# A change to a kernel

A Trainium2 kernel in raw Bass. Each change is traced through the code before it is run; then its result is given, and at the end why.

## The inputs

From the reference program:

~~~python
kernel_name = 'mk_adaln_d1_jaxref_r4_2e6611'
~~~

The reference program's inputs, by name, type and shape:

~~~text
L0_attn_x: float32 [16, 512, 256]
L0_attn_qkv_w: float32 [768, 256]
L0_attn_qkv_b: float32 [768]
L0_attn_proj_w: float32 [256, 256]
L0_attn_proj_b: float32 [256]
L0_ffn_gate_kernel: float32 [256, 16]
L0_ffn_gate_bias: float32 [16]
L0_ffn_w_gate: float32 [16, 256, 128]
L0_ffn_w_up: float32 [16, 256, 128]
L0_ffn_w_down: float32 [16, 128, 256]
L0_ffn_sw_gate: float32 [256, 256]
L0_ffn_sw_up: float32 [256, 256]
L0_ffn_sw_down: float32 [256, 256]
L0_c: float32 [16, 256]
L0_wmod: float32 [256, 1536]
~~~

## The kernel

This version passes the check below. Parts that the changes do not touch are left out, as marked.

~~~python
from contextlib import ExitStack
import numpy as np
import concourse.bass as bass
from concourse import mybir
F32 = mybir.dt.float32
F32R = mybir.dt.float32r
BF16 = mybir.dt.bfloat16
ALU = mybir.AluOpType
ACT = mybir.ActivationFunctionType
AX = mybir.AxisListType
P = 128
NB, N, C = 16, 512, 256
H, HD = 16, 16
HALF = HD // 2
E, M = 16, 128
SLOTS = E + 2
TT = N // P
CT = C // P
# ... lines 19 to 31 left out
SA, CA, GA, GPB, SB, CB, GB = range(0, 14, 2)
MODS = 14
PAIRS = H * TT // 2
RING = PAIRS + 2
TILES = H * TT
GRP = TILES // 4
LN_STEPS = 3 * TT + 1
ROPE_STEPS = 12
PART_STEPS = 8
NORM_STEPS = 4
# ... lines 42 to 49 stand in the diff
    with ctx:
        def sb(name, shape, dt=F32):
            return ctx.enter_context(nc.sbuf_tensor(name, shape, dt))
        def sem(name):
            return ctx.enter_context(nc.semaphore(name))
        wgu_hi = sb("wgu_hi", [P, SLOTS, 2, CT, M], F32R)
        wgu_lo = sb("wgu_lo", [P, SLOTS, 2, CT, M], BF16)
        wd_hi = sb("wd_hi", [P, SLOTS, C], F32R)
        wd_lo = sb("wd_lo", [P, SLOTS, C], BF16)
# ... lines 59 to 72 left out
        modB = sb("modB", [P, NB * MODS])
# ... lines 74 to 77 left out
        h1_hi = sb("h1_hi", [P, CT, N], F32R)
        h1_lo = sb("h1_lo", [P, CT, N], F32R)
# ... lines 80 to 82 left out
        xa = sb("xa", [P, TT, C])
        x2 = sb("x2", [P, TT, C])
        hf = sb("hf", [P, CT, N])
        h_hi = sb("h_hi", [P, CT, N], F32R)
        h_lo = sb("h_lo", [P, CT, N], F32R)
        cb = sb("cb", [P, 3, N])
        ff = sb("ff", [P, 2, N])
        in_hi = sb("in_hi", [P, N], F32R)
# ... lines 91 to 99 left out
        cd = nc.dram_tensor("combine_rows", [E, N], F32, kind="Internal").ap()
        S4 = ctx.enter_context(nc.psum_tensor("S4", [P, 4, N], F32))
        S = [S4[:, i, :] for i in range(4)]
        G = ctx.enter_context(nc.psum_tensor("G", [P, N], F32))
        U = ctx.enter_context(nc.psum_tensor("U", [P, N], F32))
        Y = [ctx.enter_context(nc.psum_tensor(f"Y{i}", [P, N], F32)) for i in range(2)]
        O = S[3]
# ... lines 107 to 132 left out
        c_raw = hf[:, 0, 0:CT * NB]
        c_tanh, c_silu = nrm[:, 0:CT * NB], nrm[:, CT * NB:2 * CT * NB]
        gate_mag, gate_sgn = nrm[:, 2 * CT * NB:2 * CT * NB + 2 * NB], nrm[:, 2 * CT * NB + 2 * NB:2 * CT * NB + 4 * NB]
        hft = hf[:, :, :].rearrange("p c n -> p (c n)").rearrange("p (t c) -> p t c", t=TT)
        stage = [x2[:, :, :].rearrange("p t c -> p (t c)"), ff[:, :, :].rearrange("p a n -> p (a n)")]
# ... lines 138 to 146 left out
        s_wlo = sem("s_wlo")
        s_xln = sem("s_xln")
        s_xres = sem("s_xres")
        s_ln1, s_ln2 = sem("s_ln1"), sem("s_ln2")
# ... lines 151 to 157 stand in the diff
        s_rope = sem("s_rope")
        s_pa = sem("s_pa")
        s_pp = sem("s_pp")
        s_stk = sem("s_stk")
        s_smx = sem("s_smx")
        s_rd = sem("s_rd")
# ... lines 164 to 176 left out
        s_ct = sem("s_ct")
        s_ce = sem("s_ce")
        s_cdw = sem("s_cdw")
        s_cb = [sem(f"s_cb{i}") for i in range(3)]
        cb_uses = [len(range(i, E, 3)) for i in range(3)]
        s_g, s_u = sem("s_g"), sem("s_u")
        s_fa = sem("s_fa")
        s_fd = sem("s_fd")
        s_fp = sem("s_fp")
        s_dn = sem("s_dn")
        s_ye = sem("s_ye")
        s_yt = sem("s_yt")
        s_ya = sem("s_ya")
        s_out = sem("s_out")
        s_x2 = sem("s_x2")
        def later(b):
            return not isinstance(b, int) or b > 0
# ... lines 194 to 198 left out
        ring_of, groups_of = {}, {}
        start = 0
        for e, items in enumerate(MAX_ITEMS):
            ring_of[e] = ring[start:start + items]
            start += items
        assert start == len(ring) == RING
        start = 0
        for e, groups in EXP_GROUPS.items():
            groups_of[e] = list(range(start, start + groups))
            start += groups
        assert start == GRP
        rows_slot = [next(e for e in ring_of if ("rows", k) in ring_of[e]) for k in range(2)]
        block = ctx.enter_context(nc.Block())
        @block.sync
        def _(sp):
            def load_cb(f, x):
                if x < 3:
                    last = max(k for k in range(E) if k % 3 == x)
                    if later(f):
                        sp.wait_ge(s_fp, 2 * SLOTS * (f - 1) + 2 * (SHARED + last) + 1)
                else:
                    sp.wait_ge(s_fp, 2 * SLOTS * f + 2 * (SHARED + x - 3) + 1)
                sp.dma_start(cb[:, x % 3, :], cd[x, :].partition_broadcast(P)).then_inc(s_cb[x % 3], 16)
            def shift_rows(b, half):
                sp.wait_ge(s_rd, RING * b + ring_at[("rows", half)] + 1)
                for part in range(SHIFT_ROWS):
                    dst = qs[ROWS + part:ROWS + part + 1, half * 8:half * 8 + 8, :] \
                        .rearrange("o h n -> o (h n)").rearrange("o (r q) -> o r q", q=P)
                    sp.dma_start(dst, mT[:, half, part, :]).then_inc(s_mrow[half], 16)
            def stack(n, t):
                for r in range(2):
                    sp.wait_ge(s_pp, PART_STEPS * n + 4 * t + 3 + r)
                    for g in range(GROUPS):
# ... lines 232 to 234 left out
                        sp.dma_start(dst, src).then_inc(s_stk, 16)
            def load_x_ln(b, first):
                if first:
                    sp.wait_ge(s_ht1, 2)
                else:
                    sp.wait_ge(s_x2, 16 * b)
                    sp.nop(nofuse=True)
                sp.dma_start(xa[:, :, :], x_t[b + 1]).then_inc(s_xln, 16)
            def load_x_res(b, last):
                if last:
                    sp.wait_ge(s_x2, 16 * b)
                    sp.nop(nofuse=True)
                else:
                    sp.wait_ge(s_ht1, 2 * b + 4)
# ... lines 249 to 255 stand in the diff
                if first:
                    sp.wait_ge(s_wlo, 2 * SLOTS)
                else:
                    sp.wait_ge(s_out, 16 * b)
                    sp.nop(nofuse=True)
                sp.wait_ge(s_rs, 2 * b + 2)
                sp.dma_start(x2[:, :, :], xa[:, :, :]).then_inc(s_x2, 16)
            def combine_rows(b):
                sp.wait_ge(s_ce, b + 1)
                sp.nop(nofuse=True)
                for i in range(3):
                    if later(b):
                        sp.wait_ge(s_cb[i], 16 * cb_uses[i] * b)
                        sp.nop(nofuse=True)
                sp.dma_start(cd, nrm[0:E, :]).then_inc(s_cdw, 16)
                sp.wait_ge(s_cdw, 16 * b + 16)
                sp.nop(nofuse=True)
                for x in range(3):
# ... lines 274 to 280 stand in the diff
                        shift_rows(b, 1)
                    if first:
                        if e >= 2:
                            sp.wait_ge(s_wlo, 2 * (e - 1))
# ... lines 285 to 302 stand in the diff
            for dst, src in ((c_raw.rearrange("p (c b) -> p c b", c=CT), cT.rearrange("(c p) b -> p c b", p=P)),
                             (ident[:, :], ident_in), (cos_s[:, :], cosT), (sin_s[:, :], sinT),
                             (gk_s[:, :, :], gk.rearrange("(c p) e -> p c e", p=P)),
# ... lines 306 to 309 left out
                sp.dma_start(dst, src).then_inc(s_const, 16)
            stack(0, 0)
            stack(0, 1)
            iteration(0, first=True)
            with sp.Fori(1, NB - 1) as b:
                iteration(b)
            iteration(NB - 1, last=True)
            for x in range(3, E):
                load_cb(NB - 1, x)
            store(NB - 1)
            sp.wait_ge(s_out, 16 * NB)
        @block.gpsimd
        def _(pool):
            def combine(f, e):
                pool.wait_ge(s_fd, 2 * SLOTS * f + 2 * e + 1)
                if e < SHARED:
                    pool.nop(nofuse=True)
                    pool.tensor_scalar(ff[:, e % 2, :], ff[:, e % 2, :], 0.5, None,
                                       ALU.mult).then_inc(s_fp, 1)
                else:
                    x = e - SHARED
                    pool.wait_ge(s_cb[x % 3], 16 * cb_uses[x % 3] * f + 16 * (x // 3 + 1))
                    pool.tensor_tensor(ff[:, e % 2, :], ff[:, e % 2, :], cb[:, x % 3, :],
# ... lines 333 to 339 stand in the diff
            def remainders(n, t, which):
                for r in range(2):
                    k = PART_STEPS * n + 4 * t + 2 * which + r
                    pool.wait_ge(s_pa, k + 1)
                    dst = rope_a[r] if which == 0 else parts[t][:, 2, r, :]
                    pool.tensor_tensor(dst, rope_a[r], parts[t][:, which, r, :], ALU.subtract).then_inc(s_pp, 1)
# ... lines 346 to 351 stand in the diff
                pool.tensor_tensor(wgu_lo[:, e, :, :, :].rearrange("p a c m -> p (a c m)"), st[:, 0:512],
                                   wgu_hi[:, e, :, :, :].rearrange("p a c m -> p (a c m)").bitcast(F32),
                                   ALU.subtract).then_inc(s_wlo, 1)
                pool.wait_ge(s_whi, 2 * e + 2)
                pool.tensor_tensor(wd_lo[:, e, :], st[:, 512:768],
# ... lines 357 to 383 stand in the diff
                remainders(0, t, 0)
                remainders(0, t, 1)
            iteration(0, first=True)
# ... lines 387 to 393 stand in the diff
        def _(act):
            def mod(b, k):
# ... lines 396 to 407 stand in the diff
                for j in range(4):
                    s = 4 * g + j
                    act.wait_ge(s_st, TILES * b + s + 1)
                    if j == 0 and g >= 2:
                        act.wait_ge(s_pv, GRP * b + g - 1)
                    act.activation(pt[:, g % 2, j, :], S[s % 3], ACT.Exp, scale=SM_SCALE).then_inc(s_ex, 1)
            def h_evac(n, banks, s_ht, s_he, scale, bias):
                for c in range(CT):
                    act.wait_ge(s_ht, 2 * n + 2)
                    act.activation(hf[:, c, :], banks[c], ACT.Identity, scale=mod(n, scale + c),
                                   bias=mod(n, bias + c)).then_inc(s_he, 1)
            def part_copies(n, t, which):
                for r in range(2):
# ... lines 421 to 424 left out
                    act.activation(parts[t][:, which, r, :], rope_a[r], ACT.Copy).then_inc(s_pa, 1)
            def proj_evac(b):
                for c in range(CT):
                    act.wait_ge(s_pj, 2 * b + c + 1)
                    act.activation(hf[:, c, :], S[2 + c], ACT.Identity, scale=mod(b, GA + c),
                                   bias=mod(b, GPB + c)).then_inc(s_ae, 1)
            def logits_copy(b):
                act.wait_ge(s_lg, 2 * b + 1)
                act.copy(nrm[0:E, :], S[2][0:E, :]).then_inc(s_la, 1)
            def router_tanh(b):
                act.wait_ge(s_lg, 2 * b + 2)
                if later(b):
                    act.wait_ge(s_rt, RT_STEPS * b)
                act.activation(rv[:, :, :].rearrange("p t e -> p (t e)"), S[3][:, 0:TT * E], ACT.Tanh,
                               scale=0.5).then_inc(s_la, 1)
            def combine_copy(f):
                act.wait_ge(s_ct, f + 1)
# ... lines 442 to 450 stand in the diff
                act.activation(wgu_hi[:, e, :, :, :].rearrange("p a c m -> p (a c m)"), st[:, 0:512],
                               ACT.Copy).then_inc(s_whi, 1)
# ... lines 453 to 492 stand in the diff
            h_evac(0, S[0:2], s_ht1, s_he1, CA, SA)
            for t in range(2):
                part_copies(0, t, 0)
                part_copies(0, t, 1)
            iteration(0, first=True)
# ... lines 498 to 507 stand in the diff
        def _(pe):
            def split_mm(out_ap, w_hi, w_lo, x_hi, x_lo, first, last):
# ... lines 510 to 526 stand in the diff
                                  h_hi[:, c, :], h_lo[:, c, :], c == 0, c == CT - 1)
                mm.then_inc(s_u, 1)
            def down(f, e, halves=range(CT)):
                for c in halves:
                    if c == 0:
                        pe.wait_ge(s_fa, 2 * SLOTS * f + 2 * e + 2)
                        pe.wait_ge(s_fp, 2 * SLOTS * f + 2 * e + 2)
                    mm = split_mm(Y[c][:, :], wd_hi[:, e, c * P:(c + 1) * P], wd_lo[:, e, c * P:(c + 1) * P],
                                  in_hi[:, :], in_lo[:, :], e == 0, e == SLOTS - 1)
                    if c == CT - 1:
                        mm.then_inc(s_dn, 1)
            def max_item(b, item):
                kind, k = item
                i = ring_at[item]
                banks = (S[0], S[1]) if i % 2 == 0 else (S[2], S[3])
                if i >= 2:
                    pe.wait_ge(s_rd, RING * b + i - 1)
                elif i == 0:
                    pe.wait_ge(s_stk, 16 * STACK_DMAS * (b + 1))
# ... lines 546 to 551 stand in the diff
                        mm = pe.matmul(banks[j], qs[0:ROWS, h, q * P:(q + 1) * P], ks[0:ROWS, h, :],
                                       start=True, stop=True)
                    mm.then_inc(s_smx, 1)
                else:
                    pe.wait_ge(s_mm, 4 * b + 2 * k + 2)
                    for part in range(2):
# ... lines 558 to 564 stand in the diff
                    pe.wait_ge(s_rd, RING * (b + 1))
                if quad == 2 and kt == 0:
                    pe.wait_ge(s_mrow[1], 32 * b + 32)
                for j in range(4):
# ... lines 569 to 576 stand in the diff
                        times_v(b, g - 1, range(j - 1, j + 1))
            def times_v(b, g, heads=range(4)):
# ... lines 579 to 588 left out
            def h_transposes(src, banks, s_ht):
                for c in range(CT):
                    for t in range(TT):
                        mm = pe.transpose(banks[c][:, t * P:(t + 1) * P], src[:, t, c * P:(c + 1) * P], ident[:, :])
                    mm.then_inc(s_ht, 1)
            def qk(n, t):
                if t == 0:
                    pe.wait_ge(s_hs1, 4 * n + 4)
                else:
                    pe.wait_ge(s_rope, ROPE_STEPS * n + 6)
                for r in range(2):
                    col = (2 * t + r) * P
                    for c in range(CT):
                        mm = split_mm(S[r], wqkv_hi[:, c, col:col + P], wqkv_lo[:, c, col:col + P],
                                      h1_hi[:, c, :], h1_lo[:, c, :], c == 0, c == CT - 1)
                    mm.then_inc(s_qk, 1)
            def v_proj(n):
                pe.wait_ge(s_rope, ROPE_STEPS * n + 12)
                for t in range(TT):
                    o = S[t // 2][:, (t % 2) * C:(t % 2 + 1) * C]
                    tok = slice(t * P, (t + 1) * P)
                    for c in range(CT):
                        pe.matmul(o, h1_hi[:, c, tok], wqkv_hi[:, c, 2 * C:], start=(c == 0), stop=False)
                        pe.matmul(o, h1_lo[:, c, tok], wqkv_hi[:, c, 2 * C:], start=False, stop=False)
                        mm = pe.matmul(o, upper(h1_hi[:, c, tok]), wqkv_lo[:, c, 2 * C:],
# ... lines 614 to 616 left out
            def projection(b):
                pe.wait_ge(s_nm, NORM_STEPS * Q4 * (b + 1))
                for c in range(CT):
                    for quad in range(Q4):
                        mm = pe.matmul(S[2 + c], pw_s[:, quad, c * P:(c + 1) * P], on[:, quad, :],
                                       start=(quad == 0), stop=(quad == Q4 - 1))
                    mm.then_inc(s_pj, 1)
            def back_transposes(src, s_t):
                for t in range(TT):
                    for c in range(CT):
                        o = (t % 2) * C + c * P
                        mm = pe.transpose(S[2 + t // 2][:, o:o + P], src[:, c, t * P:(t + 1) * P], ident[:, :])
                    if t % 2:
                        mm.then_inc(s_t, 1)
            def logits(b):
                pe.wait_ge(s_he2, 2 * b + 2)
                for c in range(CT):
                    mm = pe.matmul(S[2][0:E, :], gk_s[:, c, :], hf[:, c, :], start=(c == 0), stop=(c == CT - 1))
                mm.then_inc(s_lg, 1)
            def logit_transposes(b):
                pe.wait_ge(s_la, 2 * b + 1)
                pe.nop(nofuse=True)
                for t in range(TT):
                    mm = pe.transpose(S[3][:, t * E:(t + 1) * E], nrm[0:E, t * P:(t + 1) * P], ident[0:E, 0:E])
                mm.then_inc(s_lg, 1)
            def combine_transposes(f):
                pe.wait_ge(s_rt, RT_STEPS * (f + 1))
                for t in range(TT):
                    mm = pe.transpose(S[0][0:E, t * P:(t + 1) * P], comb[:, t, :], ident[:, :])
# ... lines 646 to 710 stand in the diff
                for c in range(CT):
                    mm = pe.matmul(S[2][:, k * NB:(k + 1) * NB], wmod_v[:, c, k * P:(k + 1) * P],
                                   c_silu[:, c * NB:(c + 1) * NB], start=(c == 0), stop=(c == CT - 1))
            mm.then_inc(s_modp, 1)
            pe.wait_ge(s_ln1, LN_STEPS)
            h_transposes(xa, S[0:2], s_ht1)
# ... lines 717 to 720 left out
            iteration(0, first=True)
            with pe.Fori(1, NB - 1) as b:
# ... lines 723 to 735 stand in the diff
        def _(dve):
            def gated(f, e):
                dve.wait_ge(s_fa, 2 * SLOTS * f + 2 * e + 1)
                dve.scalar_tensor_tensor(ff[:, e % 2, :], ff[:, e % 2, :], 1.0, G[:, :], ALU.add,
                                         ALU.mult).then_inc(s_fd, 1)
            def times_up(f, e):
                dve.wait_ge(s_u, SLOTS * f + e + 1)
                dve.wait_ge(s_fp, 2 * SLOTS * f + 2 * e + 1)
                dve.tensor_tensor(ff[:, e % 2, :], ff[:, e % 2, :], U[:, :], ALU.mult).then_inc(s_fd, 1)
            def max_item(b, item):
                kind, k = item
                i = ring_at[item]
                lo = 0 if i % 2 == 0 else 2
                dve.wait_ge(s_smx, RING * b + i + 1)
                if kind == "rows":
                    src = S[lo].bitcast(BF16)[0:32, 0:2 * P]
                    dve.tensor_copy(mT[:, k, :, :].rearrange("r a q -> r (a q)"), src).then_inc(s_rd, 1)
                    return
                dve.tensor_reduce(mx[:, 2 * k:2 * k + 2], S4[:, lo:lo + 2, :], AX.X, ALU.max,
                                  negate=True).then_inc(s_rd, 1)
                if k in (PAIRS // 2 - 1, PAIRS - 1):
                    half = k // (PAIRS // 2)
                    m = mx[:, 32 * half:32 * half + 32]
                    dve.wait_ge(s_rd, RING * b + i + 1)
                    dve.tensor_copy(m12[:, half, 0, :], m).then_inc(s_mm, 1)
                    dve.wait_ge(s_mm, 4 * b + 2 * half + 1)
                    dve.tensor_tensor(m12[:, half, 1, :], m, m12[:, half, 0, :], ALU.subtract).then_inc(s_mm, 1)
            def norm(b, quad):
# ... lines 764 to 767 left out
                elif later(b):
# ... lines 769 to 780 left out
            def ln_stats(n, st, mv, ve, s_ln):
                for t in range(TT):
                    dve.bn_stats(st[:, t, :], xa[:, t, :]).then_inc(s_ln, 1)
                for t in range(TT):
                    dve.wait_ge(s_ln, LN_STEPS * n + TT)
                    dve.nop(nofuse=True)
                    dve.bn_aggr(mv[:, t, :], st[:, t, :]).then_inc(s_ln, 1)
                dve.wait_ge(s_ln, LN_STEPS * n + 2 * TT)
                dve.tensor_scalar(ve[:, :], mv[:, :, 1], LN_EPS, None, ALU.add).then_inc(s_ln, 1)
            def ln_rows(n, dst, mv, r, s_ln, s_r):
                dve.wait_ge(s_r, n + 1)
# ... lines 792 to 805 stand in the diff
                for r in range(2):
                    c0, c1, op = ((cos_s, sin_s, ALU.subtract), (sin_s, cos_s, ALU.add))[r]
# ... lines 808 to 810 left out
                    dve.scalar_tensor_tensor(rope_a[r], S[0], b0, c0[:, :], ALU.add,
# ... lines 812 to 815 left out
                    elif later(n):
                        dve.wait_ge(s_nm, NORM_STEPS * Q4 * n)
                    dve.scalar_tensor_tensor(rope_b, S[1], b1, c1[:, :], ALU.add,
# ... lines 819 to 822 left out
            def v_bias(n):
                for t in range(TT):
                    dve.wait_ge(s_v, 2 * n + t // 2 + 1)
                    dve.tensor_tensor(v_heads[t][:, :, 0:HD],
                                      S[t // 2][:, (t % 2) * C:(t % 2 + 1) * C].rearrange("p (h d) -> p h d", h=H),
                                      vb_s[:, :].rearrange("p (h d) -> p h d", h=H), ALU.add).then_inc(s_vb, 1)
            def add_y(f):
                x2f = x2[:, :, :].rearrange("p t c -> p (t c)")
                dve.wait_ge(s_x2, 16 * f + 16)
                for i in range(2):
                    dve.wait_ge(s_yt, 2 * f + i + 1)
                    dve.tensor_tensor(x2f[:, i * N:(i + 1) * N], S[2 + i], x2f[:, i * N:(i + 1) * N],
                                      ALU.add).then_inc(s_ya, 1)
            def residual(b):
                xaf = xa[:, :, :].rearrange("p t c -> p (t c)")
                dve.wait_ge(s_xres, 16 * b + 16)
                for i in range(2):
                    dve.wait_ge(s_at, 2 * b + i + 1)
                    dve.tensor_tensor(xaf[:, i * N:(i + 1) * N], S[2 + i], xaf[:, i * N:(i + 1) * N],
                                      ALU.add).then_inc(s_rs, 1)
            def router(b):
                done = 0
                def step(ins):
# ... lines 846 to 849 left out
                    dve.nop(nofuse=True)
# ... lines 851 to 858 left out
                top, mid, low, gs, rank = (rs_[:, i, :] for i in range(5))
# ... lines 860 to 863 left out
                step(dve.tensor_tensor(gs, top, mid, ALU.add))
                gs3 = gs.rearrange("p (t g) -> p t g", g=4)
# ... lines 866 to 892 left out
                                              rsum[:, 2, :].unsqueeze(2).broadcast_to([P, TT, E]),
                                              ALU.mult, ALU.mult))
# ... lines 895 to 901 stand in the diff
                    late = [g // 4 - 1 for g in gs[1:] if g % 4 == 0]
                    if not first:
# ... lines 904 to 918 stand in the diff
                    if not first:
                        times_up(f, e)
                    for item in items[2:]:
                        max_item(b, item)
# ... lines 923 to 944 stand in the diff
                ins.then_inc(s_pre, 1)
                pre[0] += 1
# ... lines 947 to 958 left out
            ln_stats(0, st1, mv1, ve1, s_ln1)
            ln_rows(0, xa, mv1, rstd1, s_ln1, s_rstd1)
            dve.wait_ge(s_wq, 16)
            step(dve.tensor_copy(wqkv_hi[:, :, :], wqkv_v))
            step(dve.tensor_tensor(wqkv_lo[:, :, :], wqkv_v, wqkv_hi[:, :, :].bitcast(F32), ALU.subtract))
            dve.wait_ge(s_modp, 1)
            mp = S[2][:, 0:6 * CT * NB].rearrange("p (k b) -> p b k", b=NB)
            tab = modB[:, :].rearrange("p (b k) -> p b k", k=MODS)
            for chunk, (dst, plus) in enumerate(((SA, 0.0), (CA, 1.0), (GA, 0.0), (SB, 0.0), (CB, 1.0), (GB, 0.0))):
                step(dve.tensor_scalar(tab[:, :, dst:dst + 2], mp[:, :, 2 * chunk:2 * chunk + 2], plus, None,
                                       ALU.add))
            for dst in (GA, GB):
# ... lines 971 to 975 left out
                step(dve.tensor_scalar(sgn, sgn, 1.0, None, ALU.subtract))
                step(dve.tensor_tensor(g, mag, sgn, ALU.mult))
# ... lines 978 to 984 stand in the diff
            iteration(0, first=True)
# ... lines 986 to 992 stand in the diff
SILU_STEPS = 7
PRE_STEPS = SILU_STEPS + 2 + 6 + 10 + 1
def layouts(a):
# ... lines 996 to 1004 left out
    gate = np.concatenate([cols(a["L0_ffn_sw_gate"]), a["L0_ffn_w_gate"]])
    up = np.concatenate([cols(a["L0_ffn_sw_up"]), a["L0_ffn_w_up"]])
    gu = np.stack([gate, up], 1).reshape(SLOTS, 2, CT, P, M).transpose(0, 3, 1, 2, 4).reshape(SLOTS, P, 4 * M)
    down = np.concatenate([a["L0_ffn_sw_down"].reshape(2, M, C), a["L0_ffn_w_down"]])
# ... lines 1009 to 1011 left out
    return {
# ... lines 1013 to 1015 left out
        "gb": a["L0_ffn_gate_bias"], "wffn": np.concatenate([gu, down], axis=2),
        "cosT": np.cos(freqs), "sinT": np.sin(freqs), "ident_in": np.eye(P, dtype=f32), "tri_in": tri,
    }
def kernel(**inputs):
# ... lines 1020 to 1024 left out
    out = nc.dram_tensor("out", (NB, N, C), F32, kind="ExternalOutput").ap()
# ... lines 1026 to 1028 left out
~~~

## The check

Each version is built for the chip and then run in the instruction-level simulator with its race detector on. The run must end, and the outputs must be finite and agree with the reference within bounds. A version can fail by a data race, a semaphore race, a deadlock, NaN or inf, wrong values, a read of memory that it has not written, or a refusal by the build. The simulator fills memory that was never written with NaN and refuses most reads of bytes that still belong to an earlier tile. The race detector takes semaphore waits and drains, with what follows from them, as order. Queue order serves between TensorE's matmuls and transposes, except in the row-tile case below; on another engine it does not order a compute instruction's write after an earlier compute instruction's read, whatever the distance. It also counts as data races, when nothing orders them, two engines on one PSUM bank and 32-partition quadrant, reads included; two matmuls from different row tiles of one tiling mode into one bank and quadrant; and two Pool instructions in which different Q7 cores both read or both write the same 16 partitions, the cores being counted from each operand's start partition. A wait on an engine's compute instruction covers its earlier compute instructions. Most reads of SBUF or PSUM bytes last written under another tensor's name are refused, padding included.

## Change 1, to the kernel above

~~~diff
--- before.py
+++ after.py
@@ -42,8 +42,11 @@
 RT_STEPS = 32
 STACK_DMAS = 2 * 2 * GROUPS
 SHARED = SLOTS - E
-MAX_ITEMS = (0, 5, 5, 4, 4, 4, 4, 4, 4)
-EXP_GROUPS = {9: 4, 10: 3, 11: 3, 12: 3, 13: 3}
+MAX_ITEMS = (0, 5, 5, 5, 5, 5, 5, 4)
+EXP_GROUPS = {8: 4, 9: 3, 10: 3, 11: 3, 12: 3}
+LOAD_X = 3
+LN1_STATS, LN1_ROWS, LN1_TURN, LN1_SPLIT = 9, 10, 11, 12
+TAIL = 13
 VW = HD + 1
 def build(nc, x, cT, wmod, wqkv, qkb, vb, pw, pb, gk, gb, wffn, cosT, sinT, ident_in, tri_in, out):
     ctx = ExitStack()
@@ -151,7 +154,8 @@
         s_rstd1, s_rstd2 = sem("s_rstd1"), sem("s_rstd2")
         s_ht1, s_ht2 = sem("s_ht1"), sem("s_ht2")
         s_he1, s_he2 = sem("s_he1"), sem("s_he2")
-        s_hs1, s_hs2 = sem("s_hs1"), sem("s_hs2")
+        s_hs1 = sem("s_hs1")
+        s_hh2, s_hs2 = sem("s_hh2"), sem("s_hs2")
         s_qk = sem("s_qk")
         s_v = sem("s_v")
         s_vb = sem("s_vb")
@@ -249,7 +253,7 @@
                     sp.nop(nofuse=True)
                 sp.dma_start(xa[:, :, :], x_t[b]).then_inc(s_xres, 16)
             def store(f):
-                sp.wait_ge(s_ya, 2 * f + 2)
+                sp.wait_ge(s_ya, 2 * f + 4)
                 sp.nop(nofuse=True)
                 sp.dma_start(out_t[f], x2[:, :, :]).then_inc(s_out, 16)
             def keep_residual(b, first):
@@ -274,7 +278,7 @@
                     load_cb(b, x)
             def iteration(b, first=False, last=False):
                 f = b - 1
-                for e in range(SLOTS):
+                for e in range(0 if first else 1, SLOTS):
                     if e == rows_slot[0] + 1:
                         shift_rows(b, 0)
                     if e == rows_slot[1] + 1:
@@ -285,18 +289,18 @@
                         sp.dma_start(stage[e % 2][:, 0:768], wffn[e]).then_inc(s_stage[e % 2], 16)
                     elif 3 <= e + 1 < E:
                         load_cb(f, e + 1)
-                    if e == 3 and not last:
+                    if e == LOAD_X and not last:
                         load_x_ln(b, first)
-                    if e == rows_slot[1] + 1:
+                    if e == LN1_TURN:
                         load_x_res(b, last)
-                    if e == 14 and not last:
+                    if e == TAIL and not last:
                         stack(b + 1, 0)
-                    if e == 16 and not last:
+                    if e == TAIL + 2 and not last:
                         stack(b + 1, 1)
+                combine_rows(b)
                 if not first:
                     store(f)
                 keep_residual(b, first)
-                combine_rows(b)
             sp.dma_start(xa[:, :, :], x_t[0]).then_inc(s_xln, 16)
             sp.dma_start(wqkv_v, wqkv.rearrange("(c p) n -> p c n", p=P)).then_inc(s_wq, 16)
             sp.dma_start(wmod_v, wmod.rearrange("(c p) n -> p c n", p=P)).then_inc(s_wmod, 16)
@@ -333,7 +337,7 @@
                                        ALU.mult).then_inc(s_fp, 1)
             def in_low(f, e):
                 pool.wait_ge(s_fa, 2 * SLOTS * f + 2 * e + 2)
-                if e:
+                if e or later(f):
                     pool.wait_ge(s_dn, SLOTS * f + e)
                 pool.tensor_tensor(in_lo[:, :], ff[:, e % 2, :], in_hi[:, :].bitcast(F32),
                                    ALU.subtract).then_inc(s_fp, 1)
@@ -346,6 +350,11 @@
             def rstd(n, s_ln, ve, r, s_r):
                 pool.wait_ge(s_ln, LN_STEPS * n + 2 * TT + 1)
                 pool.tensor_tensor(r[:, :], ve[:, :], mhalf[:, :], ALU.pow).then_inc(s_r, 1)
+            def h_low(b):
+                for c in range(CT):
+                    pool.wait_ge(s_hh2, 2 * b + c + 1)
+                    pool.tensor_tensor(h_lo[:, c, :], hf[:, c, :], h_hi[:, c, :].bitcast(F32),
+                                       ALU.subtract).then_inc(s_hs2, 1)
             def weights_lo(e):
                 pool.wait_ge(s_whi, 2 * e + 1)
                 st = stage[e % 2]
@@ -357,27 +366,31 @@
                                    wd_hi[:, e, :].bitcast(F32), ALU.subtract).then_inc(s_wlo, 1)
             def iteration(b, first=False, last=False):
                 f = b - 1
-                for e in range(SLOTS):
+                for e in range(0 if first else 1, SLOTS):
                     if first:
                         weights_lo(e)
-                    else:
+                    if e == SLOTS - 1:
+                        h_low(b)
+                    if not first:
                         combine(f, e)
                     if not last:
-                        if e == 7:
+                        if e == LN1_ROWS:
                             rstd(b + 1, s_ln1, ve1, rstd1, s_rstd1)
-                        if e == 14:
+                        if e == TAIL:
                             remainders(b + 1, 0, 0)
-                        if e == 16:
+                        if e == TAIL + 2:
                             remainders(b + 1, 1, 1)
                     if not first:
                         in_low(f, e)
                     if not last:
-                        if e == 14:
+                        if e == TAIL:
                             remainders(b + 1, 0, 1)
-                        if e == 15:
+                        if e == TAIL + 1:
                             remainders(b + 1, 1, 0)
-                    if e == 15:
+                    if e == TAIL + 1:
                         rstd(b, s_ln2, ve2, rstd2, s_rstd2)
+                combine(b, 0)
+                in_low(b, 0)
             pool.wait_ge(s_pre, 1)
             rstd(0, s_ln1, ve1, rstd1, s_rstd1)
             for t in range(2):
@@ -387,7 +400,7 @@
             with pool.Fori(1, NB - 1) as b:
                 iteration(b)
             iteration(NB - 1, last=True)
-            for e in range(SLOTS):
+            for e in range(1, SLOTS):
                 combine(NB - 1, e)
                 in_low(NB - 1, e)
         @block.scalar
@@ -396,12 +409,12 @@
                 return modB[:, bass.ds(b * MODS + k, 1)]
             def gate_tanh(f, e):
                 act.wait_ge(s_g, SLOTS * f + e + 1)
-                if e >= 2:
+                if e >= 2 or later(f):
                     act.wait_ge(s_fp, 2 * SLOTS * f + 2 * e - 2)
                 act.activation(ff[:, e % 2, :], G[:, :], ACT.Tanh, scale=0.5).then_inc(s_fa, 1)
             def in_high(f, e):
                 act.wait_ge(s_fd, 2 * SLOTS * f + 2 * e + 2)
-                if e:
+                if e or later(f):
                     act.wait_ge(s_dn, SLOTS * f + e)
                 act.activation(in_hi[:, :], ff[:, e % 2, :], ACT.Copy).then_inc(s_fa, 1)
             def exp_group(b, g):
@@ -442,9 +455,14 @@
                 act.copy(nrm[0:E, :], S[0][0:E, :]).then_inc(s_ce, 1)
             def y_evac(f):
                 act.wait_ge(s_dn, SLOTS * (f + 1))
-                act.wait_ge(s_fp, 2 * SLOTS * (f + 1))
-                for c in range(CT):
-                    act.activation(ff[:, c, :], Y[c][:, :], ACT.Copy, scale=mod(f, GB + c)).then_inc(s_ye, 1)
+                for c in range(CT):
+                    act.activation(hf[:, c, :], Y[c][:, :], ACT.Copy, scale=mod(f, GB + c)).then_inc(s_ye, 1)
+            def h_high(b, first):
+                act.wait_ge(s_he2, 2 * b + 2)
+                if not first:
+                    act.wait_ge(s_u, SLOTS * b)
+                for c in range(CT):
+                    act.activation(h_hi[:, c, :], hf[:, c, :], ACT.Copy).then_inc(s_hh2, 1)
             def weights_hi(e):
                 act.wait_ge(s_stage[e % 2], 16 * (e // 2 + 1))
                 st = stage[e % 2]
@@ -453,40 +471,46 @@
                 act.activation(wd_hi[:, e, :], st[:, 512:768], ACT.Copy).then_inc(s_whi, 1)
             def iteration(b, first=False, last=False):
                 f = b - 1
-                for e in range(SLOTS):
-                    if e == 9 and not last:
-                        h_evac(b + 1, S[0:2], s_ht1, s_he1, CA, SA)
+                for e in range(0 if first else 1, SLOTS):
+                    if e == LN1_TURN and not last:
+                        h_evac(b + 1, (G[:, :], U[:, :]), s_ht1, s_he1, CA, SA)
+                    gs = groups_of.get(e, [])
+                    if e == LN1_TURN:
+                        for g in gs[0:1]:
+                            exp_group(b, g)
                     if first:
                         weights_hi(e)
                     else:
                         gate_tanh(f, e)
-                        if e == 0:
-                            combine_copy(f)
-                    gs = groups_of.get(e, [])
-                    for g in gs[0:3]:
+                    for g in gs[1:3] if e == LN1_TURN else gs[0:3]:
                         exp_group(b, g)
-                    if e == 14 and not last:
+                    if e == TAIL and not last:
                         part_copies(b + 1, 0, 0)
-                    if e == 16 and not last:
+                    if e == TAIL + 2 and not last:
                         part_copies(b + 1, 1, 1)
-                    if e == 17:
+                    if e == TAIL + 3:
                         logits_copy(b)
+                    if e == SLOTS - 1:
+                        h_high(b, first)
+                        combine_copy(b)
+                        gate_tanh(b, 0)
                     if not first:
                         in_high(f, e)
                     for g in gs[3:]:
                         exp_group(b, g)
-                    if e == 14:
+                    if e == TAIL:
                         if not last:
                             part_copies(b + 1, 0, 1)
                         proj_evac(b)
-                    if e == 15 and not last:
+                    if e == TAIL + 1 and not last:
                         part_copies(b + 1, 1, 0)
-                    if e == 16:
+                    if e == TAIL + 2:
                         h_evac(b, S[2:4], s_ht2, s_he2, CB, SB)
-                    if e == 17:
+                    if e == TAIL + 3:
                         router_tanh(b)
                 if not first:
                     y_evac(f)
+                in_high(b, 0)
             act.wait_ge(s_const, 16 * CONST_DMAS)
             act.activation(c_tanh, c_raw, ACT.Tanh, scale=0.5).then_inc(s_cact, 1)
             act.wait_ge(s_pre, PRE_STEPS)
@@ -498,10 +522,8 @@
             with act.Fori(1, NB - 1) as b:
                 iteration(b)
             iteration(NB - 1, last=True)
-            for e in range(SLOTS):
+            for e in range(1, SLOTS):
                 gate_tanh(NB - 1, e)
-                if e == 0:
-                    combine_copy(NB - 1)
                 in_high(NB - 1, e)
             y_evac(NB - 1)
         @block.tensor
@@ -510,17 +532,19 @@
                 pe.matmul(out_ap, w_hi, x_hi, start=first, stop=False)
                 pe.matmul(out_ap, w_hi, x_lo, start=False, stop=False)
                 return pe.matmul(out_ap, w_lo, upper(x_hi), start=False, stop=last)
-            def gate(f, e):
-                if e:
+            def gate(f, e, turned=False):
+                if e == 0:
+                    pe.wait_ge(s_hs2, 2 * f + 2)
+                if e or later(f):
                     pe.wait_ge(s_fd, 2 * SLOTS * f + 2 * e - 1)
-                else:
-                    pe.wait_ge(s_hs2, 4 * f + 4)
+                if e == LN1_TURN and turned:
+                    pe.wait_ge(s_he1, 2 * f + 6)
                 for c in range(CT):
                     mm = split_mm(G[:, :], wgu_hi[:, e, 0, c, :], wgu_lo[:, e, 0, c, :],
                                   h_hi[:, c, :], h_lo[:, c, :], c == 0, c == CT - 1)
                 mm.then_inc(s_g, 1)
             def up(f, e):
-                if e:
+                if e or later(f):
                     pe.wait_ge(s_fd, 2 * SLOTS * f + 2 * e)
                 for c in range(CT):
                     mm = split_mm(U[:, :], wgu_hi[:, e, 1, c, :], wgu_lo[:, e, 1, c, :],
@@ -546,6 +570,8 @@
                     pe.wait_ge(s_vb, TT * (b + 1))
                     if later(b):
                         pe.wait_ge(s_ce, b)
+                elif later(b):
+                    pe.wait_ge(s_ya, 2 * b)
                 if kind == "pair":
                     for j in range(2):
                         h, q = divmod(2 * k + j, TT)
@@ -558,7 +584,7 @@
                         mm = pe.transpose(banks[0].bitcast(BF16)[0:32, part * P:(part + 1) * P],
                                           m12[:, k, part, :], ident_b[:, :])
                     mm.then_inc(s_smx, 1)
-            def scores_times_v(b, g, last):
+            def scores_times_v(b, g):
                 quad, kt = divmod(g, TT)
                 if g == 0:
                     pe.wait_ge(s_mrow[0], 32 * b + 32)
@@ -569,8 +595,6 @@
                     s, h = 4 * g + j, 4 * quad + j
                     if s >= 3:
                         pe.wait_ge(s_ex, TILES * b + s - 2)
-                    elif s < 2 and not last:
-                        pe.wait_ge(s_he1, 2 * b + s + 3)
                     pe.matmul(S[s % 3], ks[0:ROWS + SHIFT_ROWS, h, kt * P:(kt + 1) * P],
                               qs[0:ROWS + SHIFT_ROWS, h, :], start=True, stop=True).then_inc(s_st, 1)
                     if g and j % 2:
@@ -646,65 +670,69 @@
                 mm.then_inc(s_ct, 1)
             def iteration(b, first=False, last=False):
                 f = b - 1
-                for e in range(SLOTS):
+                for e in range(0 if first else 1, SLOTS):
                     items = ring_of.get(e, [])
                     gs = groups_of.get(e, [])
+                    if e == LN1_TURN and not last:
+                        pe.wait_ge(s_ln1, LN_STEPS * (b + 2))
+                        if not first:
+                            pe.wait_ge(s_fd, 2 * SLOTS * f + 2 * e)
+                        h_transposes(xa, (G[:, :], U[:, :]), s_ht1)
+                        for g in gs[0:1]:
+                            scores_times_v(b, g)
                     if not first:
-                        gate(f, e)
+                        gate(f, e, turned=not last)
                     for item in items[0:2]:
                         max_item(b, item)
-                    for g in gs[0:1]:
-                        scores_times_v(b, g, last)
-                    if e == 14:
+                    if e != LN1_TURN or last:
+                        for g in gs[0:1]:
+                            scores_times_v(b, g)
+                    if e == TAIL:
                         times_v(b, GRP - 1)
                         if not last:
                             qk(b + 1, 0)
-                    if e == 15 and not last:
+                    if e == TAIL + 1 and not last:
                         qk(b + 1, 1)
-                    if e == 16 and not last:
+                    if e == TAIL + 2 and not last:
                         v_proj(b + 1)
+                    if e == TAIL + 3:
+                        logits(b)
                     if not first:
                         up(f, e)
-                        if e == 0:
-                            pe.wait_ge(s_vb, TT * (b + 1))
-                            combine_transposes(f)
-                        if e == 17:
-                            logits(b)
-                    elif e == 17:
-                        logits(b)
+                    if e == TAIL + 3:
+                        logit_transposes(b)
                     for g in gs[1:2]:
-                        scores_times_v(b, g, last)
-                    if e and not first:
+                        scores_times_v(b, g)
+                    if not first:
                         down(f, e - 1, range(CT)[0:1])
                     for g in gs[2:3]:
-                        scores_times_v(b, g, last)
-                    if e and not first:
+                        scores_times_v(b, g)
+                    if not first:
                         down(f, e - 1, range(CT)[1:])
                     for item in items[2:]:
                         max_item(b, item)
                     for g in gs[3:]:
-                        scores_times_v(b, g, last)
-                    if e == rows_slot[1] and not last:
-                        pe.wait_ge(s_ln1, LN_STEPS * (b + 2))
-                        pe.wait_ge(s_rd, RING * b + RING - 1)
-                        h_transposes(xa, S[0:2], s_ht1)
-                    if e == 14:
+                        scores_times_v(b, g)
+                    if e == TAIL:
                         projection(b)
-                    if e == 15:
+                    if e == TAIL + 1:
                         pe.wait_ge(s_ae, 2 * b + 2)
                         back_transposes(hf, s_at)
-                    if e == 16:
+                    if e == TAIL + 2:
                         pe.wait_ge(s_ln2, LN_STEPS * (b + 1))
                         h_transposes(hft, S[2:4], s_ht2)
-                    if e == 17:
-                        logit_transposes(b)
+                if not last:
+                    pe.wait_ge(s_vb, TT * (b + 2))
+                combine_transposes(b)
+                gate(b, 0)
+                up(b, 0)
                 if not first:
                     down(f, SLOTS - 1)
                     y_back(f, 2 * b + 2)
             def y_back(f, router_reads):
                 pe.wait_ge(s_la, router_reads)
                 pe.wait_ge(s_ye, 2 * f + 2)
-                back_transposes(ff, s_yt)
+                back_transposes(hf, s_yt)
             pe.wait_ge(s_wmod, 16)
             pe.wait_ge(s_pre, SILU_STEPS)
             for k in range(6 * CT):
@@ -723,13 +751,10 @@
                 iteration(b)
             iteration(NB - 1, last=True)
             f = NB - 1
-            for e in range(SLOTS):
+            for e in range(1, SLOTS):
                 gate(f, e)
                 up(f, e)
-                if e == 0:
-                    combine_transposes(f)
-                else:
-                    down(f, e - 1)
+                down(f, e - 1)
             down(f, SLOTS - 1)
             y_back(f, 2 * NB)
         @block.vector
@@ -792,14 +817,14 @@
                 for t in range(TT):
                     dve.tensor_scalar(dst[:, t, :], xa[:, t, :], mv[:, t, 0:1], r[:, t:t + 1],
                                       ALU.subtract, ALU.mult).then_inc(s_ln, 1)
-            def split_h(n, hi, lo, s_he, s_hs):
-                for c in range(CT):
-                    dve.wait_ge(s_he, 2 * n + c + 1)
-                    dve.tensor_copy(hi[:, c, :], hf[:, c, :]).then_inc(s_hs, 1)
-                for c in range(CT):
-                    dve.wait_ge(s_hs, 4 * n + c + 1)
-                    dve.tensor_tensor(lo[:, c, :], hf[:, c, :], hi[:, c, :].bitcast(F32),
-                                      ALU.subtract).then_inc(s_hs, 1)
+            def split_h1(n):
+                for c in range(CT):
+                    dve.wait_ge(s_he1, 2 * n + c + 1)
+                    dve.tensor_copy(h1_hi[:, c, :], hf[:, c, :]).then_inc(s_hs1, 1)
+                for c in range(CT):
+                    dve.wait_ge(s_hs1, 4 * n + c + 1)
+                    dve.tensor_tensor(h1_lo[:, c, :], hf[:, c, :], h1_hi[:, c, :].bitcast(F32),
+                                      ALU.subtract).then_inc(s_hs1, 1)
             def rope(n, t):
                 b0, b1 = qkb_s[:, 2 * t:2 * t + 1], qkb_s[:, 2 * t + 1:2 * t + 2]
                 k = 6 * t
@@ -895,7 +920,7 @@
                 assert done == RT_STEPS, done
             def iteration(b, first=False, last=False):
                 f = b - 1
-                for e in range(SLOTS):
+                for e in range(0 if first else 1, SLOTS):
                     items = ring_of.get(e, [])
                     gs = groups_of.get(e, [])
                     early = [g // 4 - 1 for g in gs[0:1] if g and g % 4 == 0]
@@ -904,15 +929,15 @@
                         gated(f, e)
                     for item in items[0:2]:
                         max_item(b, item)
-                    if e == 9 and not last:
-                        split_h(b + 1, h1_hi, h1_lo, s_he1, s_hs1)
+                    if e == LN1_SPLIT and not last:
+                        split_h1(b + 1)
                     for quad in early:
                         norm(b, quad)
-                    if e == 14:
+                    if e == TAIL:
                         norm(b, Q4 - 1)
                         if not last:
                             rope(b + 1, 0)
-                    if e == 16:
+                    if e == TAIL + 2:
                         ln_rows(b, hft, mv2, rstd2, s_ln2, s_rstd2)
                         if not last:
                             v_bias(b + 1)
@@ -923,22 +948,24 @@
                     for quad in late:
                         norm(b, quad)
                     if not last:
-                        if e == 6:
+                        if e == LN1_STATS:
                             dve.wait_ge(s_xln, 16 * b + 32)
                             ln_stats(b + 1, st1, mv1, ve1, s_ln1)
-                        if e == 7:
+                        if e == LN1_ROWS:
                             ln_rows(b + 1, xa, mv1, rstd1, s_ln1, s_rstd1)
-                    if e == 15:
+                    if e == TAIL + 1:
                         if not last:
                             rope(b + 1, 1)
                         residual(b)
                         dve.wait_ge(s_rs, 2 * b + 2)
                         ln_stats(b, st2, mv2, ve2, s_ln2)
+                    if e == TAIL + 3:
+                        router(b)
+                gated(b, 0)
+                times_up(b, 0)
                 if first:
-                    dve.wait_ge(s_wlo, 2 * SLOTS)
-                split_h(b, h_hi, h_lo, s_he2, s_hs2)
-                router(b)
-                if not first:
+                    dve.nop(nofuse=True).then_inc(s_ya, 2)
+                else:
                     add_y(f)
             pre = [0]
             def step(ins):
@@ -978,7 +1005,7 @@
             step(dve.tensor_tensor(tab[:, :, GPB:GPB + 2], tab[:, :, GA:GA + 2],
                                    pb_s[:, :].unsqueeze(1).broadcast_to([P, NB, 2]), ALU.mult))
             assert pre[0] == PRE_STEPS, pre[0]
-            split_h(0, h1_hi, h1_lo, s_he1, s_hs1)
+            split_h1(0)
             rope(0, 0)
             rope(0, 1)
             v_bias(0)
@@ -986,7 +1013,7 @@
             with dve.Fori(1, NB - 1) as b:
                 iteration(b)
             iteration(NB - 1, last=True)
-            for e in range(SLOTS):
+            for e in range(1, SLOTS):
                 gated(NB - 1, e)
                 times_up(NB - 1, e)
             add_y(NB - 1)
~~~

### Trace

1. Inventory, in diff order.
 - Constants: rings move to slots 1-7, exp groups to 8-12; new LOAD_X 3, LN1_STATS/ROWS/TURN/SPLIT 9 to 12, TAIL 13.
 - New semaphore `s_hh2`.
 - SP: `store` waits `2 * f + 4`; loops start at 1 unless first; `combine_rows` precedes `store` and `keep_residual`.
 - Pool: `h_low` writes `h_lo`; `combine(b, 0)` and `in_low(b, 0)` close the iteration.
 - Act: `h_high` writes `h_hi`; `y_evac` writes `hf`; LN1 evacuation reads G and U; `combine_copy(b)` and `gate_tanh(b, 0)` sit at e=17; `in_high(b, 0)` ends the iteration.
 - PE: LN1 transposes into G/U at e=11; `combine_transposes`, `gate(b, 0)`, `up(b, 0)` precede `down(f, 17)`.
 - DVE: `split_h1`, router at e=16, `gated(b, 0)` and `times_up(b, 0)` after the loop, a nop adding 2 to `s_ya`.

2. Ring and group counts. `MAX_ITEMS` sums to 6*5+4 = 34 = PAIRS + 2. `EXP_GROUPS` sums to 4+3+3+3+3 = 16 = GRP. Both asserts hold.

3. `s_ya`. The first iteration adds 2; each `add_y` adds 2. After `add_y(f)` the value is 2+2(f+1) = 2f+4, which is what `store` waits for. Ring item 1 of iteration b waits for 2b: b=1 needs the nop's 2, b=2 needs `add_y(0)` and gets 4. Does the nop's increment leave S[2]/S[3] exposed for b=1? Their last users in iteration 0 are `logits_copy` and `router_tanh`, and `combine_transposes(0)` on PE waits `s_rt`. Ordered by that wait.

4. `stage[1]` is `ff`. The removed `dve.wait_ge(s_wlo, 2 * SLOTS)` protected it; now `gate_tanh(0, 0)` writes `ff[:, 0, :]` with no `s_fp` wait. It waits for `s_g` 1; `gate(0, 0)` waits `s_hs2` 2; Pool raises that in `h_low(0)`, after `weights_lo(17)`. A wait on an engine's compute instruction covers its earlier compute instructions, so it is ordered.

5. `h_hi` and `h_lo`. `h_high` for b=1 waits `s_u` 18, the last `up(0, 17)`, and the gates are earlier on PE. `h_low` follows through `s_hh2` 2b+c+1. `gate(b, 0)` waits `s_hs2` 2b+2. Both operands of `h_low` lie in SBUF, legal for Pool.

6. LN1 in G and U. At b=1, e=11, f=0: PE waits `s_fd` 22, which is `times_up(0, 10)`, so both banks have been read. `h_evac(2, ...)` brings `s_he1` to 6 = 2f+6, and `gate(f, 11)` waits for that. Act performs that evacuation before `gate_tanh(0, 11)`, so the wait is satisfiable. DVE's `ln_rows` at e=10 needs Pool's `rstd`, placed after `combine(0, 10)`, which needs only `gated(0, 10)`. No cycle there.

7. `hf` now also holds the y result. `y_evac(f)` waits `s_dn` 18(f+1). PE issues `down(f, 17)` after `gate(b, 0)`, which waited for `h_low`, the last reader of `hf`. The next overwrite (`h_evac` at e=11, which waits `s_ht1`; in the last trip `proj_evac`, which waits `s_pj`; after it `y_evac(15)`, which waits `s_dn`) waits for a later PE instruction than the back transposes. Closed.

8. Counts around the turn, middle trip b=1, f=0. `s_fd`: `gated(0, 17)` gives 35, `times_up(0, 17)` gives 36, then `gated(1, 0)` 37. `gate(1, 0)` waits 35 and `up(1, 0)` waits 36; both match. `s_fp`: `in_low(0, 16)` 34, `combine(0, 17)` 35, `in_low(0, 17)` 36, `combine(1, 0)` 37. `gate_tanh(1, 0)` waits 34, so `ff[:, 0, :]` is free.

9. `s_fa` at the same turn. Act's text at e=17 is `gate_tanh(f, e)`, then `h_high`, `combine_copy(b)`, `gate_tanh(b, 0)`, and only then `in_high(f, e)`. After `in_high(0, 16)` the value is 34. Then:
 - `gate_tanh(0, 17)`: 35
 - `gate_tanh(1, 0)`: 36
 - `in_high(0, 17)`: 37
 - `in_high(1, 0)`: 38.
 Does each waiter still meet its own producer? `gated(1, 0)` waits 36+1 = 37: late but safe. `in_low(0, 17)` waits `2 * SLOTS * f + 2 * e + 2` = 36. That value is now reached by `gate_tanh(1, 0)`, before `in_high(0, 17)` has written `in_hi`.

10. Does another wait close this? `in_low(0, 17)` also waits `s_dn` 17, from `down(0, 16)`; that precedes the write. Its Pool predecessor `combine(0, 17)` waits `s_fd` 35, from `gated(0, 17)`. None covers `times_up(0, 17)` (`s_fd` 36) or `in_high(0, 17)`. The path through `gate_tanh(1, 0)` reaches `gate(1, 0)`, which waits `s_fd` 35 only, so even `times_up(0, 17)`, which writes `ff[:, 1, :]`, is not ordered before the read `ff[:, e % 2, :]` of `in_low`.
 Thus Pool reads `in_hi` while Act's `in_high(0, 17)` may write it, and Pool reads `ff[:, 1, :]` unordered with DVE's write.

11. Consumers. `down(0, 17)` waits `s_fa` 36 and `s_fp` 36. Neither includes `in_high(0, 17)`. PE has passed `up(1, 0)`, whose `s_fd` 36 covers `times_up`, but the Act copy after it is still not covered. So PE's read of `in_hi` races with Act too.

12. First and last trips. In iteration 0 no `in_high(f, ...)` exists, so `gate_tanh(0, 0)` gives 1 and `in_high(0, 0)` gives 2: correct. The slots 1-16 of b=1 keep the old alternation. Every later iteration, b=1 to 15, repeats the swap at e=17. The final tail loop keeps gate then in_high order, so it is sound.

13. Could a deadlock come earlier? `gate_tanh(b, 0)` on Act needs `gate(b, 0)`. PE before that needs `s_vb` (DVE, e=15), `s_rt` (DVE router, e=16, fed by `router_tanh` at Act e=16) and `s_hs2` (Pool, before `combine(f, 17)`). `down(f, 16)` needs `s_fa` 34 and `s_fp` 34, both earlier. SP's `combine_rows(b)` needs `s_ce` b+1 from Act ahead of `gate_tanh(b, 0)`; its `cb` reloads need at most `s_fp` 35 from `combine(f, 17)`. Everything is reachable, so the run arrives at the swapped pair. The omitted waits in `norm` and the router are not judged.

14. Weighing. The fault in steps 9-11 is met at the end of iteration 1, on every schedule, since no wait orders the accesses. `s_fa` is raised by one engine in a fixed order, so this is not ambiguity of increments but missing order on `in_hi` and `ff`. Wrong values could follow, but the race detector should report the data race first.

Verdict before the run: it fails with a data race (chance of passing: 3 in 100).

### Result

The version failed with a data race.

~~~text
RaceCondition: Single-core race (core 0)
READ(ff) without proper synchronization with prior op WRITE(ff) which is DVE instruction #363, but this READ is only synchronized with DVE instructions through #362.
Prior Instruction I-6548 : DVE TensorTensor wait:S[s_fp]>=R[DVE_tmp_6540] out=[dt.float32@ff_set+512:[[1024, 128], [1, 512]]] in=[dt.float32@ff_set+512:[[1024, 128], [1, 512]], dt.float32@U_set:[[512, 128], [1, 512]]] op=AluOpType.mult  update:S[s_fd]++1
Current Instruction I-868 :  PL TensorTensor wait:S[s_dn]>=R[Pool_tmp_865] out=[dt.float32r@in_lo_set:[[512, 128], [1, 512]]] in=[dt.float32@ff_set+512:[[1024, 128], [1, 512]], dt.float32@in_hi_set:[[512, 128], [1, 512]]] op=AluOpType.subtract  update:S[s_fp]++1
~~~

## Trying a fix

Steps 9 and 10 already found this. DVE instruction #363 (I-6548) is a `times_up` on the upper half of `ff`; Pool's I-868 is an `in_low`, synchronized with DVE only through #362. A repair must raise `s_fa` for `in_high(f, 17)` before `gate_tanh(b, 0)`, restoring counts 36 and 37.

~~~diff
--- before.py
+++ after.py
@@ -494,7 +494,8 @@
                         h_high(b, first)
                         combine_copy(b)
-                        gate_tanh(b, 0)
                     if not first:
                         in_high(f, e)
+                    if e == SLOTS - 1:
+                        gate_tanh(b, 0)
                     for g in gs[3:]:
                         exp_group(b, g)
~~~

At b=1 the counts become 35, 36 for `in_high(0, 17)`, 37 for `gate_tanh(1, 0)`, 38, so `in_low`, `down` and `gated` each meet their own producer. No cycle arises: `in_high(0, 17)` needs `s_fd` 36, whose `up(0, 17)` and `combine(0, 17)` precede the turn, and `s_dn` 17. Iteration 0 is unchanged. The main risk is a second fault in the large change, in left-out waits of `norm`, `rope` or the router. Chance of passing: 73 in 100.

The patched version passed the check.

The run confirms that the printed order passes with `in_high(f, 17)` ahead of `gate_tanh(b, 0)`; it was not run on a chip. The patch cures the fault, since `s_fa` 36 again means a finished `in_hi`. It gives up the early tanh at the turn, which now queues behind a step that waits for `times_up(f, 17)`. Restoring the order is therefore not the only repair, as the try's "must" had it: counting the tanh and the copy on separate semaphores, with each waiter on its own producer's count, would keep it. The feared second fault did not show.

## Why change 1 failed

The rule is that a wait for at least a count is released by whichever increment reaches that count, not by the step it was written for. Here `gate_tanh(1, 0)` reached 36 before `in_high(0, 17)`. The message shows `in_low` unordered after `times_up` but names no slot; slot 17 comes from the arithmetic of `s_fa`.

Before the change the two Act steps alternated through slot 17, so the copy alone could supply the count that `in_low` and `down` wait for, and the copy itself waits for `times_up`.

A chip could be harmed. The Trainium skill's architecture overview says engines synchronize only through semaphores, and its PSUM page calls the ScalarE queue strict FIFO. Pool is released before the later `in_high(0, 17)` and can subtract a stale `in_hi` (not run).

The trace in hindsight. The trace's forecast was right, and steps 9 and 10 decided it. Step 6 is false in "which needs only `gated(0, 10)`": `combine(0, 10)` also has x = 8 and waits `s_cb[2]` at 48 for f = 0. The first result settles the `ff[:, 1, :]` race. The `in_hi` races of steps 10 and 11 follow from the code but were not reported; the patched version has neither, since the copy supplies 36 before `in_low` and `down` start. Steps 3 and 13 leaned on router code that is partly left out, and step 13 left `norm` unjudged; the patched version's pass shows no fault there.

To carry over. When a change reorders steps that raise one semaphore, such as a step of the next round moved ahead of one of this round, recount every threshold around the move and check which instruction now reaches it.
